# Two-layer network with cross-attention, sequence mixing, feed-forward and expert routing

A Trainium2 kernel in raw Bass, and a series of changes to it. Each change is traced through the code, then its result is given.

The kernel runs its stages in order on one core, each engine with its own program and the dependencies between engines carried by named semaphores. Stage D is a masked cross-attention over 64 batches, four per loop trip, with the first batches and the last ones written out around the loop. SP fills a four-slot ring with context and mask, the pool engine builds the block-diagonal queries `d_qb` and the mask operand `d_mb`, and PE forms scores in banks 0 to 3, transposes in banks 4 and 5, keys and averages in bank 6 and values in bank 7. DVE takes maxima, normalises and folds the averages into `d_aT`, while ACT evacuates keys and values and computes the exponentials. PE runs the scores of batch b + 1 beside the transposes of batch b and the averages of batch b - 1.

## The inputs

The reference program's inputs, by name, type and shape:

~~~text
x: float32 [64, 32, 128]
ctx_1024: float32 [64, 257, 128]
mask_Bx1xSxS2_bk1: bool [64, 1, 32, 257]
L0_xattn_Wk: float32 [128, 128]
L0_xattn_Wv: float32 [128, 128]
L0_xattn_bv: float32 [128]
L0_xattn_Wq: float32 [128, 128]
L0_xattn_bq: float32 [128]
L0_xattn_Wo: float32 [128, 128]
L0_xattn_bo: float32 [128]
L0_attn_w_in: float32 [256, 128]
L0_attn_b_in: float32 [256]
L0_attn_w_dt: float32 [128, 128]
L0_attn_b_dt: float32 [128]
L0_attn_A_log: float32 [128, 16]
L0_attn_w_B: float32 [16, 128]
L0_attn_b_B: float32 [16]
L0_attn_w_C: float32 [16, 128]
L0_attn_b_C: float32 [16]
L0_attn_D: float32 [128]
L0_attn_w_out: float32 [128, 128]
L0_attn_b_out: float32 [128]
L0_attn_gamma: float32 [128]
L0_attn_beta: float32 [128]
L0_ffn_w1: float32 [512, 128]
L0_ffn_conv_w: float32 [512, 1, 3]
L0_ffn_conv_b: float32 [512]
L0_ffn_w2: float32 [128, 512]
L1_xattn_w_q: float32 [128, 128]
L1_xattn_b_q: float32 [128]
L1_xattn_w_k: float32 [128, 128]
L1_xattn_b_k: float32 [128]
L1_xattn_w_v: float32 [128, 128]
L1_xattn_b_v: float32 [128]
L1_xattn_w_o: float32 [128, 128]
L1_xattn_b_o: float32 [128]
L1_attn_xp_mu: float32 [128]
L1_attn_xp_W1: float32 [160, 128]
L1_attn_xp_W2: float32 [128, 160]
L1_attn_x_bias: float32 [5, 128]
L1_attn_r_W: float32 [512, 128]
L1_attn_w_A: float32 [64, 128]
L1_attn_w_B: float32 [512, 64]
L1_attn_w_b: float32 [512]
L1_attn_k_W: float32 [512, 128]
L1_attn_v_W: float32 [128, 128]
L1_attn_g_A: float32 [64, 128]
L1_attn_g_B: float32 [128, 64]
L1_attn_g_b: float32 [128]
L1_attn_bonus: float32 [4, 128]
L1_attn_gn_w: float32 [128]
L1_attn_gn_b: float32 [128]
L1_attn_o_W: float32 [128, 128]
L1_ffn_router_w: float32 [128, 8]
L1_ffn_router_b: float32 [8]
L1_ffn_w1: float32 [8, 128, 1024]
L1_ffn_w2: float32 [8, 512, 128]
~~~

## The kernel

This version passes the check below. Parts that the changes do not touch are left out, as marked.

~~~python
from contextlib import ExitStack
import numpy as np
import concourse.bass as bass
from concourse import mybir
ALU = mybir.AluOpType
ACT = mybir.ActivationFunctionType
AX = mybir.AxisListType
F32 = mybir.dt.float32
BF16 = mybir.dt.bfloat16
U8 = mybir.dt.uint8
P = 128
B, S, D = 64, 32, 128
T = B * S
NT = T // P
CH = 512
NC = T // CH
TPC = CH // P
K2 = 257
K2P = 258
KW = 86
NSTATE = 16
HID = 512
NH, DK = 16, 8
RH = 4
NE = 8
EPS = 1e-5
MAGIC = 1.5 * 2.0 ** 23
NEG = -(2.0 ** 100)
WCOLS = [("wqT", 128), ("wk", 128), ("wvT", 128), ("woT", 128),
# ... lines 30 to 34 left out
VCOLS = [("bq", 1), ("bv", 1), ("bin", 2), ("bdt", 1), ("alog", 16), ("Dskip", 1),
# ... lines 36 to 38 left out
RCOLS = [("bo", 128), ("bout", 128), ("gamma", 128), ("beta", 128), ("xbo", 128),
         ("bB", 16), ("bC", 16), ("rb", 8)]
CCOLS = [("ident", 128), ("headsel", 128), ("heads", NH * 32), ("negsel", 128), ("levels", 5 * 64), ("expert", 9 * 128), ("evals", 8), ("ones", 32)]
def columns(cols):
    at, out = 0, {}
    for name, n in cols:
        out[name] = (at, n)
        at += n
    return out, at
WAT, WN = columns(WCOLS)
VAT, VN = columns(VCOLS)
RAT, RN = columns(RCOLS)
CAT, CN = columns(CCOLS)
LEVELS = [1, 2, 4, 8, 16]
def shape_constants():
# ... lines 54 to 57 left out
    c[:, at("headsel")] = (p[:, None] // DK % 4 == p[None, :] // S)
    c[:, at("heads")] = (p[:, None] // DK == np.arange(NH * S)[None, :] // S)
    c[:, at("negsel")] = np.where(p[:, None] % S == p[None, :] % S, NEG / 4, 0.0)
    c[:, at("levels")] = np.concatenate([p[:, None] // n == 2 * (np.arange(64)[None, :] // n) for n in LEVELS], 1)
# ... lines 62 to 68 left out
def build_program(nc, x_d, ctxn_d, ctxT_d, mask_d, w_d, v_d, r_d, c_d, we_d, out_d, stop="F"):
    with ExitStack() as ctx:
        def sb(name, shape, dt=F32):
            return ctx.enter_context(nc.sbuf_tensor(name, shape, dt))
        sems = {}
        def sem(name):
            if name not in sems:
                sems[name] = ctx.enter_context(nc.semaphore(name))
            return sems[name]
        psum = ctx.enter_context(nc.psum_tensor("psum", [P, 8 * CH], F32))
        bank = [psum[:, i * CH:(i + 1) * CH] for i in range(8)]
        def banks(i, n):
            return psum[:, i * CH:(i + n) * CH]
        W = sb("weights", [P, WN])
        V = sb("vectors", [P, VN])
        R = sb("rows", [P, RN])
        C = sb("constants", [P, CN])
# ... lines 86 to 94 left out
        AR = 28800
        arena = sb("arena", [P, AR])
        ring = sb("ring", [P, 4, 4 * 3 * D])
        RING_AT = AR - 4 * 4 * K2P
        ctxT_ring = [arena[:, RING_AT + j * 4 * K2P:RING_AT + (j + 1) * 4 * K2P] for j in range(4)]
        def w(name, lo=0, hi=None, rows=P):
            a, n = WAT[name]
            return W[0:rows, a + lo:a + (n if hi is None else hi)]
        def vec(name, j=0):
            return V[:, VAT[name][0] + j:VAT[name][0] + j + 1]
        def row(name):
            return R[:, RAT[name][0]:RAT[name][0] + RAT[name][1]]
        def const(name, lo=0, hi=None):
            a, n = CAT[name]
            return C[:, a + lo:a + (n if hi is None else hi)]
        ident = const("ident")
        class Room:
            def __init__(self, at=0):
                self.at = at
            def take(self, n, dt=F32):
                words = n if dt == F32 else (n + 1) // 2
                a = arena[:, self.at:self.at + words]
                self.at += words
                assert self.at <= AR, self.at
                return a if dt == F32 else a.bitcast(dt)
        chain = {"dve": 0, "act": 0, "pool": 0}
        def link(eng, name, ins):
            chain[name] += 1
            ins.then_inc(sem(name + "_chain"), 1)
            eng.wait_ge(sem(name + "_chain"), chain[name])
# ... lines 125 to 141 left out
        def ln_pool(pool, k):
            for c in range(NC):
                pool.wait_ge(sem("ln_var"), NC * k + c + 1)
                pool.tensor_tensor(ln_rstd[:, 4 * c:4 * c + 4], ln_var[:, 4 * c:4 * c + 4], neg_half[:, :],
                                   ALU.pow).then_inc(sem("ln_rstd"), 1)
        def ln_pe(pe, k, kt):
            for c in range(NC):
                pe.wait_ge(sem("ln_xn"), NC * k + c + 1)
                if c >= 2:
                    pe.wait_ge(sem("ln_T"), NC * kt + c - 1)
                for t in range(4):
                    ins = pe.transpose(bank[6 + c % 2][:, t * P:(t + 1) * P], xn_tok[:, 4 * c + t, :], ident)
                ins.then_inc(sem("ln_tr"), 1)
        def ln_act(act, kt):
            for c in range(NC):
                act.wait_ge(sem("ln_tr"), NC * kt + c + 1)
                act.activation(xnT[:, c * CH:(c + 1) * CH], bank[6 + c % 2][:, :], ACT.Copy)\
                   .then_inc(sem("ln_T"), 1)
        ra = Room()
        a_qT = ra.take(T)
        a_ctxn = [ring[:, j, :].rearrange("p (b k d) -> p b k d", b=4, k=3) for j in range(4)]
        a_ctxT = ctxT_ring
        a_qk = [ra.take(P) for _ in range(2)]
        a_nmax = [ra.take(1) for _ in range(2)]
# ... lines 166 to 172 left out
        def a_load(sp, j, g):
            sp.dma_start(a_ctxn[j][0:KW], ctxn_d[bass.ds(g, 1), :, :].rearrange("g p (b k d) -> p (g b) k d", b=4, k=3))\
              .then_inc(sem(f"a_ctx{j}"), 16)
            sp.dma_start(a_ctxT[j], ctxT_d[bass.ds(g, 1), :, :].rearrange("g p k -> p (g k)"))\
              .then_inc(sem(f"a_ctx{j}"), 16)
        def a_sp(sp):
            for j in range(4):
                a_load(sp, j, j)
            with sp.Fori(0, NT // 4 - 1) as r:
                i = r * 4
                for j in range(4):
                    sp.wait_ge(sem("a_pv"), i + j + 1)
                    a_load(sp, j, i + 4 + j)
        def a_pe(pe):
# ... lines 187 to 192 left out
            with pe.Fori(0, NT // 4) as r:
                i = r * 4
                for pair in (0, 2):
# ... lines 196 to 199 left out
                    for u in (0, 1):
# ... lines 201 to 203 left out
                        for b in range(4):
                            ins = pe.matmul(bank[u][32 * b:32 * b + 32, 0:K2], a_qk[u][:, 32 * b:32 * b + 32],
                                            a_ctxT[j][:, b * K2P:b * K2P + K2], start=True, stop=True)
                        ins.then_inc(sem("a_s"), 1)
                    for u in (0, 1):
# ... lines 209 to 229 left out
        def a_act(act):
            ln_act(act, 0)
            for c in range(NC):
                act.wait_ge(sem("a_qproj"), c + 1)
                act.activation(a_qT[:, c * CH:(c + 1) * CH], bank[c][:, :], ACT.Identity, bias=vec("bq"))\
                   .then_inc(sem("a_qT"), 1)
            with act.Fori(0, NT // 2) as r:
# ... lines 237 to 241 left out
                for u in (0, 1):
                    act.wait_ge(sem("a_max"), i + u + 1)
                    act.activation(a_p[u][:, 0:K2], bank[u][:, 0:K2], ACT.Exp, bias=a_nmax[u],
                                   accum_out=a_sum[u]).then_inc(sem("a_exp"), 1)
                for u in (0, 1):
# ... lines 247 to 249 left out
                for u in (0, 1):
                    act.wait_ge(sem("a_v"), i + u + 1)
                    act.activation(a_av[u], bank[6 + u][:, P:2 * P], ACT.Identity, bias=vec("bv"))\
                       .then_inc(sem("a_av"), 1)
        def a_pool(pool):
            ln_pool(pool, 0)
        def a_dve(dve):
            dve.wait_ge(sem("x_load"), 16)
            ln_dve(dve, 0, x_tok, lambda c: None)
            for u in (0, 1):
                ins = dve.memset(a_pn[u][:, K2:3 * KW], 0.0)
            link(dve, "dve", ins)
            dve.wait_ge(sem("row_load"), 16)
# ... lines 263 to 265 left out
            with dve.Fori(0, NT // 2) as r:
                i = r * 2
                for u in (0, 1):
                    dve.wait_ge(sem("a_s"), i + u + 1)
                    dve.tensor_reduce(a_nmax[u], bank[u][:, 0:K2], AX.X, ALU.max, negate=True)\
                       .then_inc(sem("a_max"), 1)
                for u in (0, 1):
                    dve.wait_ge(sem("a_exp"), i + u + 1)
                    dve.reciprocal(a_rs[u], a_sum[u]).then_inc(sem("a_rs"), 1)
                for u in (0, 1):
                    dve.wait_ge(sem("a_rs"), i + u + 1)
                    dve.tensor_scalar(a_pn[u][:, 0:K2], a_p[u][:, 0:K2], a_rs[u], None, ALU.mult)\
                       .then_inc(sem("a_pn"), 1)
                for u in (0, 1):
# ... lines 280 to 290 left out
        HT = T // 2
# ... lines 292 to 297 left out
        def steps(a):
            return a.rearrange("p (b s) -> p b s", s=S)
# ... lines 300 to 353 left out
        def b_act(act):
            ln_act(act, 1)
            for c in range(NC):
                act.wait_ge(sem("b_xsp"), c + 1)
                act.activation(b_xs[:, c * CH:(c + 1) * CH], bank[c], ACT.Identity, bias=vec("bin", 0))\
                   .then_inc(sem("b_xs"), 1)
                act.wait_ge(sem("b_zp"), c + 1)
                act.activation(b_z[:, c * CH:(c + 1) * CH], bank[4 + c % 2], ACT.Silu, bias=vec("bin", 1))\
                   .then_inc(sem("b_z"), 1)
            for c in range(NC):
                act.wait_ge(sem("b_relu"), c + 1)
                act.activation(b_t1[:, c * CH:(c + 1) * CH], bank[c], ACT.Abs, bias=vec("bdt"))\
                   .then_inc(sem("b_abs"), 1)
            act.activation(b_aexp, V[:, VAT["alog"][0]:VAT["alog"][0] + NSTATE], ACT.Exp)\
               .then_inc(sem("b_aexp"), 1)
            act.wait_ge(sem("b_abs"), NC)
            link(act, "act", act.activation(b_t2, b_t1, ACT.Exp, scale=-1.0))
            act.activation(b_t1, b_t2, ACT.Ln, bias=1.0).then_inc(sem("b_log1p"), 1)
            act.wait_ge(sem("b_dt"), 1)
            act.wait_ge(sem("b_azero"), 1)
# ... lines 374 to 378 left out
        def b_dve(dve):
# ... lines 380 to 383 left out
            for c in range(NC):
                dve.wait_ge(sem("b_dtp"), c + 1)
                dve.tensor_scalar(b_dt[:, c * CH:(c + 1) * CH], bank[c], vec("bdt"), 0.0, ALU.add, ALU.max)\
                   .then_inc(sem("b_relu"), 1)
            dve.wait_ge(sem("b_aexp"), 1)
# ... lines 389 to 391 left out
            dve.tensor_tensor(b_dtx, b_dt, b_xs, ALU.mult).then_inc(sem("b_dt"), 1)
            dve.tensor_scalar(b_y, b_xs, vec("Dskip"), None, ALU.mult).then_inc(sem("b_skip"), 1)
            dve.wait_ge(sem("b_dt"), 1)
            dve.wait_ge(sem("row_load"), 16)
# ... lines 396 to 460 left out
        def quant_scales(dve, at, n, which):
            m, s, d = c_m[:, at:at + n], c_s[:, at:at + n], c_dq[:, at:at + n]
            link(dve, "dve", dve.tensor_scalar(m, m, 1e-5, None, ALU.max))
            link(dve, "dve", dve.reciprocal(s, m))
            dve.tensor_scalar(d, m, 1.0 / 127.0, c_wmean[:, which:which + 1], ALU.mult, ALU.mult)
            link(dve, "dve", dve.tensor_scalar(s, s, 127.0, None, ALU.mult))
        def c_pool(pool):
            ln_pool(pool, 3)
        def c_dve(dve):
# ... lines 470 to 498 left out
            def conv(j):
                for n, (tap, lo) in enumerate(((0, 0), (2, 2))):
                    dve.wait_ge(sem("c_mid"), j + 1)
                    if n:
                        dve.wait_ge(sem("c_left"), j + 1)
                    dve.scalar_tensor_tensor(out=steps(c_t[j % 2]), in0=c_hp[j % 2][:, :, lo:lo + S],
                                             scalar=vec("convw", 3 * j + tap), in1=steps(c_t[j % 2]),
                                             op0=ALU.mult, op1=ALU.add)\
                       .then_inc(sem("c_right" if n else "c_left"), 1)
# ... lines 508 to 570 left out
            def to_tokens(tt):
                for j in range(4):
                    ins = pe.transpose(bank[tt % 4][:, j * P:(j + 1) * P], c_hs[j][:, tt * P:(tt + 1) * P], ident)
                ins.then_inc(sem("c_ht"), 1)
# ... lines 575 to 591 left out
                if tt + 4 < NT:
                    to_tokens(tt + 4)
        def c_act(act):
            for c in range(NC):
                act.wait_ge(sem("c_Rp"), c + 1)
                act.activation(c_R[:, c * CH:(c + 1) * CH], bank[4 + c % 2], ACT.Copy).then_inc(sem("c_R"), 1)
                act.wait_ge(sem("c_qt"), c + 1)
                act.activation(c_qT[:, c * CH:(c + 1) * CH], bank[6 + c % 2][:, 0:CH // 2].bitcast(BF16), ACT.Copy)\
                   .then_inc(sem("c_qT"), 1)
            def silu(j):
                act.wait_ge(sem("c_right"), j + 1)
                act.activation(c_hs[j], c_t[j % 2], ACT.Silu).then_inc(sem("c_hs"), 1)
            for j in range(4):
                if j >= 2:
                    silu(j - 2)
                    act.wait_ge(sem("c_hs"), j - 1)
                act.wait_ge(sem("c_hp"), 4 * j + 4)
                act.activation(steps(c_t[j % 2]), c_hp[j % 2][:, :, 1:S + 1], ACT.Identity,
                               scale=vec("convw", 3 * j + 1), bias=vec("convb", j)).then_inc(sem("c_mid"), 1)
            silu(2)
            silu(3)
            for g in range(NC):
                act.wait_ge(sem("c_scale2"), g + 1)
                for t in range(4):
                    tt = 4 * g + t
                    if g >= 1:
                        act.wait_ge(sem("c_q2"), tt - 3)
                    act.activation(c_q2f[t], bank[t], ACT.Copy, scale=c_s[:, NT + tt:NT + tt + 1], bias=MAGIC)\
                       .then_inc(sem("c_q2f"), 1)
                for t in range(4):
                    tt = 4 * g + t
                    act.wait_ge(sem("c_q2t"), tt + 1)
                    act.activation(c_q2T[t], bank[4 + tt % 2][:, 0:CH // 2].bitcast(BF16)
                                   .rearrange("p (k n) -> p k n", k=4), ACT.Copy).then_inc(sem("c_q2T"), 1)
        rd = Room()
        d_qT, d_aT = rd.take(T), rd.take(T)
        d_qb = [rd.take(4 * P) for _ in range(4)]
        d_mb = [rd.take(K2 + 1, BF16) for _ in range(4)]
        d_neg = rd.take(P, BF16)
        d_kT = [rd.take(K2P) for _ in range(2)]
        d_v = [rd.take(3 * P).rearrange("p (k n) -> p k n", k=3) for _ in range(2)]
        d_p = [rd.take(4 * K2P).rearrange("p (c k) -> p c k", c=4) for _ in range(2)]
        d_nmax = [rd.take(4) for _ in range(2)]
        d_sum = [rd.take(4) for _ in range(2)]
        d_rs = [rd.take(4) for _ in range(2)]
        d_pT = [rd.take(4 * 3 * P).rearrange("p (c k n) -> p c k n", c=4, k=3) for _ in range(2)]
        d_tmp = rd.take(P)
        d_msk = [rd.take(68).bitcast(U8) for _ in range(4)]
        d_keys = bank[6][:, P:P + K2P]
        assert rd.at <= RING_AT
        STEPS = B // 4 - 1
        def d_load(sp, j, r):
            sp.dma_start(ctxT_ring[j][:, 0:K2P],
                         ctxT_d[bass.ds(r, 1), :, j * K2P:(j + 1) * K2P].rearrange("g p k -> p (g k)"))\
              .then_inc(sem(f"d_ctx{j}"), 16)
            for c in range(4):
                sp.dma_start(d_msk[j][32 * c:32 * c + 32, 0:K2],
                             mask_d[bass.ds(4 * r + j, 1), :, :].rearrange("g s k -> s (g k)"))\
                  .then_inc(sem(f"d_ctx{j}"), 16)
        def d_sp(sp):
            sp.wait_ge(sem("x_done"), 2 * NC)
            for j in range(4):
                d_load(sp, j, 0)
            with sp.Fori(0, STEPS) as r:
                for j in range(4):
                    sp.wait_ge(sem("d_vp"), r * 4 + j + 1)
                    sp.wait_ge(sem("d_mb"), r * 4 + j + 1)
                    d_load(sp, j, r + 1)
        def d_pool(pool):
            ln_pool(pool, 4)
            pool.wait_ge(sem("ln_xn"), 5 * NC)
            pool.tensor_tensor(x_tok[:, :, :], x_tok[:, :, :],
                               row("xbo").unsqueeze(1).broadcast_to([P, NT, D]), ALU.add)\
                .then_inc(sem("d_xbo"), 1)
            pool.wait_ge(sem("d_qT"), NC)
            def operands(b, j, r):
                pool.wait_ge(sem(f"d_ctx{j}"), r * 80 + 80)
                pool.tensor_tensor(d_qb[j].rearrange("p (h s) -> p h s", h=NH),
                                   const("heads").rearrange("p (h s) -> p h s", h=NH),
                                   d_qT[:, bass.ds(b * S, S)].unsqueeze(1).broadcast_to([P, NH, S]),
                                   ALU.mult)
                pool.tensor_copy(d_mb[j][:, 0:K2], d_msk[j][:, 0:K2]).then_inc(sem("d_mb"), 1)
            operands(0, 0, 0)
            operands(1, 1, 0)
            operands(2, 2, 0)
            with pool.Fori(0, STEPS) as r:
                for j in range(4):
                    pool.wait_ge(sem("d_s"), r * 8 + 2 * j + 2)
                    operands(r * 4 + j + 3, (j + 3) % 4, r + (j + 3) // 4)
            pool.wait_ge(sem("d_s"), STEPS * 8 + 2)
            operands(STEPS * 4 + 3, 3, STEPS)
        def d_pe(pe):
            ln_pe(pe, 4, 2)
            for c in range(NC):
                pe.wait_ge(sem("ln_T"), 2 * NC + c + 1)
                pe.matmul(bank[c], w("xq"), xnT[:, c * CH:(c + 1) * CH], start=True, stop=True)\
                  .then_inc(sem("d_qp"), 1)
            pe.wait_ge(sem("d_neg"), 1)
            pe.wait_ge(sem("d_qT"), NC)
            def project_k(b, j, r, first=False):
                pe.wait_ge(sem(f"d_ctx{j}"), r * 80 + 80)
                if not first:
                    pe.wait_ge(sem("d_diag"), b - 1)
                pe.matmul(d_keys, w("xk"), ctxT_ring[j][:, 0:K2P], start=True, stop=True)\
                  .then_inc(sem("d_kp"), 1)
            def project_v(b, j, first=False):
                if not first:
                    pe.wait_ge(sem("d_v"), b)
                for k in range(3):
                    ins = pe.matmul(bank[7][0:KW, k * P:(k + 1) * P], ctxT_ring[j][:, k * KW:(k + 1) * KW],
                                    w("xv"), start=True, stop=True)
                ins.then_inc(sem("d_vp"), 1)
            def scores(b, j, half, first=False):
                if half == 0:
                    pe.wait_ge(sem("d_mb"), b + 1)
                    pe.wait_ge(sem("d_kT"), b + 1)
                if not first:
                    pe.wait_ge(sem("d_exp"), b * 2 - 1 + half)
                for c in (2 * half, 2 * half + 1):
                    pe.matmul(bank[c][:, 0:K2], d_qb[j][:, c * P:(c + 1) * P], d_kT[j % 2][:, 0:K2],
                              start=True, stop=False)
                    ins = pe.matmul(bank[c][:, 0:K2], d_neg, d_mb[j][:, 0:K2], start=False, stop=True)
                ins.then_inc(sem("d_s"), 1)
            def transposed(b, j, c):
                if c % 2 == 0:
                    pe.wait_ge(sem("d_pn"), b * 2 + 1 + c // 2)
                if c >= 2:
                    pe.wait_ge(sem(("d_pTv", "d_pTa")[c % 2]), b * 2 + 1)
                for k in range(3):
                    ins = pe.transpose(bank[4 + c % 2][0:KW, k * P:(k + 1) * P],
                                       d_p[j % 2][:, c, k * KW:(k + 1) * KW], ident)
                ins.then_inc(sem("d_t"), 1)
            def averages(b, j, last=False):
                if not last:
                    pe.wait_ge(sem("d_kT"), b + 3)
                pe.wait_ge(sem("d_v"), b + 1)
                pe.wait_ge(sem("d_pTv"), b * 2 + 2)
                pe.wait_ge(sem("d_pTa"), b * 2 + 2)
                pe.wait_ge(sem("d_diag"), b + 1)
                for k in range(3):
                    for c in range(4):
                        ins = pe.matmul(bank[6][32 * c:32 * c + 32, 0:P], d_v[j % 2][0:KW, k, 32 * c:32 * c + 32],
                                        d_pT[j % 2][0:KW, c, k, :], start=(k == 0), stop=(k == 2))
                ins.then_inc(sem("d_pv"), 1)
            def step(b, j, r, left=3, first=False):
                n, jn = b + 1, (j + 1) % 4
                if left > 0:
                    scores(n, jn, 0)
                if not first:
                    averages(b - 1, j - 1, last=(left == 0))
                transposed(b, j, 0)
                transposed(b, j, 1)
                if left > 0:
                    scores(n, jn, 1)
                if left > 1:
                    project_k(b + 2, (j + 2) % 4, r + (j + 2) // 4)
                if left > 0:
                    project_v(n, jn)
                transposed(b, j, 2)
                transposed(b, j, 3)
            project_k(0, 0, 0, first=True)
            project_v(0, 0, first=True)
            scores(0, 0, 0, first=True)
            scores(0, 0, 1, first=True)
            project_k(1, 1, 0, first=True)
            step(0, 0, 0, first=True)
            with pe.Fori(0, STEPS) as r:
                for j in range(1, 5):
                    step(r * 4 + j, j, r)
            for j in range(1, 4):
                step(STEPS * 4 + j, j, STEPS, left=3 - j)
            averages(B - 1, 3, last=True)
            pe.wait_ge(sem("d_aT"), B)
            for c in range(NC):
                for t in range(4):
                    tt = 4 * c + t
                    ins = pe.matmul(bank[c][:, t * P:(t + 1) * P], d_aT[:, tt * P:(tt + 1) * P], w("xo"),
                                    start=True, stop=True)
                ins.then_inc(sem("d_out"), 1)
        def d_act(act):
            ln_act(act, 2)
            def keys(b, j):
                act.wait_ge(sem("d_kp"), b + 1)
                act.activation(d_kT[j % 2], d_keys, ACT.Identity, bias=vec("xbk")).then_inc(sem("d_kT"), 1)
            def values(b, j):
                act.wait_ge(sem("d_vp"), b + 1)
                act.activation(d_v[j % 2][0:KW], bank[7][0:KW, 0:3 * P].rearrange("p (k n) -> p k n", k=3), ACT.Copy)\
                   .then_inc(sem("d_v"), 1)
            def exps(b, j, half):
                act.wait_ge(sem("d_max"), b * 2 + 1 + half)
                for c in (2 * half, 2 * half + 1):
                    ins = act.activation(d_p[j % 2][:, c, 0:K2], bank[c][:, 0:K2], ACT.Exp,
                                         bias=d_nmax[j % 2][:, c:c + 1], accum_out=d_sum[j % 2][:, c:c + 1])
                ins.then_inc(sem("d_exp"), 1)
            def out_of_bank_5(b, j, c):
                act.wait_ge(sem("d_t"), b * 4 + c + 1)
                act.activation(d_pT[j % 2][0:KW, c], bank[5][0:KW, 0:3 * P].rearrange("p (k n) -> p k n", k=3), ACT.Copy)\
                   .then_inc(sem("d_pTa"), 1)
            def step(b, j, left=3):
                jn = (j + 1) % 4
                if left > 0:
                    exps(b + 1, jn, 0)
                out_of_bank_5(b, j, 1)
                if left > 1:
                    keys(b + 2, (j + 2) % 4)
                if left > 0:
                    exps(b + 1, jn, 1)
                    values(b + 1, jn)
                out_of_bank_5(b, j, 3)
            keys(0, 0)
            values(0, 0)
            exps(0, 0, 0)
            exps(0, 0, 1)
            keys(1, 1)
            step(0, 0)
            with act.Fori(0, STEPS) as r:
                for j in range(1, 5):
                    step(r * 4 + j, j)
            for j in range(1, 4):
                step(STEPS * 4 + j, j, left=3 - j)
        def d_dve(dve):
            ln_dve(dve, 4, x_tok, lambda c: dve.wait_ge(sem("x_done"), NC + c + 1))
            dve.tensor_copy(d_neg, const("negsel")).then_inc(sem("d_neg"), 1)
            for u in range(2):
                ins = dve.memset(d_p[u][:, :, K2], 0.0)
            link(dve, "dve", ins)
            for c in range(NC):
                dve.wait_ge(sem("d_qp"), c + 1)
                dve.tensor_scalar(d_qT[:, c * CH:(c + 1) * CH], bank[c], vec("xbq"), float(DK) ** -0.5,
                                  ALU.add, ALU.mult).then_inc(sem("d_qT"), 1)
            def maxima(b, j, half):
                dve.wait_ge(sem("d_s"), b * 2 + 1 + half)
                cs = slice(2 * half, 2 * half + 2)
                dve.tensor_reduce(d_nmax[j % 2][:, cs],
                                  banks(2 * half, 2).rearrange("p (c k) -> p c k", c=2)[:, :, 0:K2],
                                  AX.X, ALU.max, negate=True).then_inc(sem("d_max"), 1)
            def normalised(b, j, half):
                cs = slice(2 * half, 2 * half + 2)
                dve.wait_ge(sem("d_exp"), b * 2 + 1 + half)
                dve.reciprocal(d_rs[j % 2][:, cs], d_sum[j % 2][:, cs]).then_inc(sem("d_rs"), 1)
                dve.wait_ge(sem("d_rs"), b * 2 + 1 + half)
                for c in (2 * half, 2 * half + 1):
                    ins = dve.tensor_scalar(d_p[j % 2][:, c, 0:K2], d_p[j % 2][:, c, 0:K2],
                                            d_rs[j % 2][:, c:c + 1], None, ALU.mult)
                ins.then_inc(sem("d_pn"), 1)
            def out_of_bank_4(b, j, c):
                dve.wait_ge(sem("d_t"), b * 4 + c + 1)
                dve.tensor_copy(d_pT[j % 2][0:KW, c], bank[4][0:KW, 0:3 * P].rearrange("p (k n) -> p k n", k=3))\
                   .then_inc(sem("d_pTv"), 1)
            def own_blocks(b):
                dve.wait_ge(sem("d_pv"), b + 1)
                dve.scalar_tensor_tensor(out=d_tmp, in0=bank[6][:, 0:P], scalar=vec("xbv"), in1=const("headsel"),
                                         op0=ALU.add, op1=ALU.mult).then_inc(sem("d_diag"), 1)
            def folded(b):
                dve.wait_ge(sem("d_diag"), b + 2)
                dve.tensor_reduce(d_aT[:, bass.ds(b * S, S)], d_tmp.rearrange("p (h s) -> p s h", h=4),
                                  AX.X, ALU.add).then_inc(sem("d_aT"), 1)
            def step(b, j, first=False, last=False):
                jn = (j + 1) % 4
                if not last:
                    maxima(b + 1, jn, 0)
                if not first:
                    own_blocks(b - 1)
                out_of_bank_4(b, j, 0)
                if not first:
                    folded(b - 1)
                if not last:
                    maxima(b + 1, jn, 1)
                    normalised(b + 1, jn, 0)
                out_of_bank_4(b, j, 2)
                if not last:
                    normalised(b + 1, jn, 1)
            dve.nop().then_inc(sem("d_diag"), 1)
            maxima(0, 0, 0)
            maxima(0, 0, 1)
            normalised(0, 0, 0)
            normalised(0, 0, 1)
            step(0, 0, first=True)
            with dve.Fori(0, STEPS) as r:
                for j in range(1, 5):
                    step(r * 4 + j, j)
            for j in range(1, 4):
                step(STEPS * 4 + j, j, last=(j == 3))
            own_blocks(B - 1)
            folded(B - 1)
# ... lines 877 to 893 left out
        MIX = ("r", "w", "k", "v", "g")
# ... lines 895 to 916 left out
        def chunk(a, c):
            return a[:, c * CH:(c + 1) * CH]
        def head_chunk(a, h, c):
            return a[:, h * T + c * CH:h * T + (c + 1) * CH]
        def sides(a, n):
            return a.rearrange("p (b s n) -> p b s n", s=2, n=n)
# ... lines 923 to 943 left out
        def e_pe(pe):
            ln_pe(pe, 5, 3)
            o = [0]
            def product(lhsT, rhs, m=P):
                if o[0] >= 6:
                    e, n = out_count[o[0] - 6]
                    pe.wait_ge(sem("e_left_" + e), n)
                ins = pe.matmul(bank[2 + o[0] % 6][0:m, :], lhsT, rhs, start=True, stop=True)
                ins.then_inc(sem("e_out"), 1)
                o[0] += 1
# ... lines 954 to 962 left out
            def mixing(q):
                c, n = units[q]
                if q >= 2:
                    pe.wait_ge(sem("e_m"), q - 1)
                if n < 4:
                    rows = slice(32 * n, 32 * n + 32)
                    pe.matmul(bank[q % 2], W[rows, WAT["rW2Ta"][0]:WAT["rW2Ta"][0] + P], chunk(e_xlA, c)[rows, :],
                              start=True, stop=True).then_inc(sem("e_x5"), 1)
                else:
                    pe.matmul(bank[q % 2], w("rW2Tb", rows=32), chunk(e_xlB, c)[0:32, :],
                              start=True, stop=True).then_inc(sem("e_x5"), 1)
# ... lines 974 to 1008 left out
            for c in range(NC):
                pe.matmul(bank[4 + c], zeros[:, 0:P], zeros[:, :], start=True, stop=False, skip_group_check=True)
            pe.wait_ge(sem("e_dg"), 1)
            def decayed(m):
# ... lines 1013 to 1023 left out
            def outputs(m):
                l, h = jobs[m]
                pe.wait_ge(sem("e_at"), m + 1)
                for g in range(NT):
                    out = sides(banks(4, 4)[32 * h:32 * h + 32, g * P:(g + 1) * P], LEVELS[l])[:, :, 1, :]
                    ins = pe.matmul(out, e_vt[:, g * P + 32 * h:g * P + 32 * h + 32],
                                    e_at[m % 2][:, g * 64:(g + 1) * 64],
                                    start=False, stop=(l == len(LEVELS) - 1), skip_group_check=True)
                ins.then_inc(sem("e_o"), 1)
            for m in range(len(jobs)):
# ... lines 1034 to 1052 left out
        def e_act(act):
# ... lines 1054 to 1058 left out
            for o, (q, kind, h, e) in enumerate(outs):
# ... lines 1060 to 1068 left out
                elif kind == "w":
                    act.activation(head_chunk(e_e, h, c), src, ACT.Exp, bias=vec("wb", h))\
                       .then_inc(sem("e_left_act"), 1)
                else:
                    act.activation(chunk(e_sg, c), src, ACT.Identity, bias=vec("gb")).then_inc(sem("e_left_act"), 1)
            act.wait_ge(sem("e_left_act"), seen["act"])
            for h in range(RH):
# ... lines 1076 to 1080 left out
            for c in range(NC):
                act.wait_ge(sem("ln_tr"), 4 * NC + c + 1)
                act.activation(chunk(e_w, c), bank[6 + c % 2], ACT.Identity, scale=vec("gnw"), bias=vec("gnb"))\
                   .then_inc(sem("ln_T"), 1)
        def e_dve(dve):
# ... lines 1086 to 1091 left out
            for c in range(NC):
                if c >= 2:
                    dve.wait_ge(sem("e_xlp"), c - 1)
                dve.scalar_tensor_tensor(out=e_xi[c % 2], in0=chunk(e_delta, c), scalar=vec("mu"),
                                         in1=chunk(xnT, c), op0=ALU.mult, op1=ALU.add).then_inc(sem("e_xm"), 1)
            dve.wait_ge(sem("e_xlp"), NC)
            last_out = {q: o for o, (q, kind, _, _) in enumerate(outs) if kind not in ("w", "g")}
            def evacuate(q):
                for o, (q2, kind, h, e) in enumerate(outs):
                    if q2 != q or e != "dve":
                        continue
                    c = units[q][0]
                    dve.wait_ge(sem("e_out"), o + 1)
                    dst = head_chunk(e_k, h, c) if kind == "k" else chunk(e_vT, c)
                    dve.tensor_copy(dst, bank[2 + o % 6]).then_inc(sem("e_left_dve"), 1)
            for q, (c, n) in enumerate(units):
                dve.wait_ge(sem("e_x5"), q + 1)
                if q >= 2:
                    dve.wait_ge(sem("e_out"), last_out[q - 2] + 1)
                dve.scalar_tensor_tensor(out=e_xi[q % 2], in0=bank[q % 2], scalar=vec("xbias", n),
                                         in1=chunk(e_delta, c), op0=ALU.add, op1=ALU.mult).then_inc(sem("e_m"), 1)
                dve.wait_ge(sem("e_m"), q + 1)
# ... lines 1114 to 1120 left out
            for h in range(RH):
                if h >= 2:
                    dve.wait_ge(sem("e_diag"), h - 1)
                dve.scalar_tensor_tensor(out=e_ruk[h % 2], in0=e_r[:, h * T:(h + 1) * T], scalar=vec("bonus", h),
                                         in1=e_k[:, h * T:(h + 1) * T], op0=ALU.mult, op1=ALU.mult)\
                   .then_inc(sem("e_ruk"), 1)
# ... lines 1127 to 1169 left out
        JOBS = 5
        TURNS = NE // 2
        def over_experts(a):
            return a.unsqueeze(2).broadcast_to([P, NT, NE])
        def f_sp(sp):
            sp.wait_ge(sem("e_o"), len(LEVELS) * RH)
            for s in range(2):
                sp.dma_start(ring[:, s, :], we_d[s, :, :]).then_inc(sem(f"f_w{s}"), 16)
            with sp.Fori(0, TURNS - 1) as r:
                for s in range(2):
                    sp.wait_ge(sem("f_y"), r * 8 + 4 * s + 4)
                    sp.dma_start(ring[:, s, :], we_d[bass.ds(r * 2 + 2 + s, 1), :, :]
                                 .rearrange("e p n -> p (e n)")).then_inc(sem(f"f_w{s}"), 16)
        def f_pool(pool):
            ln_pool(pool, 7)
        def f_pe(pe):
# ... lines 1186 to 1193 left out
            for c in range(NC):
                pe.matmul(bank[4 + c], zeros[:, 0:P], zeros[:, :], start=True, stop=False, skip_group_check=True)
            pe.wait_ge(sem("f_ind"), 1)
            for tt in range(NT):
# ... lines 1198 to 1200 left out
            def token_mask(e, c, pair):
                pe.matmul(bank[2 * pair], f_sel[:, bass.ds(e * P, P)], chunk(f_indT, c), start=True, stop=True)\
                  .then_inc(sem("f_bc"), 1)
            def hidden(u, v, c, slot, j, pair):
                m = u * JOBS + 1 + j
                pe.wait_ge(sem("f_left"), m)
                weights = ring[:, slot, :]
                pe.matmul(bank[2 * pair], weights[:, j * P:(j + 1) * P], f_xe[v % 2], start=True, stop=True)\
                  .then_inc(sem("f_A"), 1)
                pe.matmul(bank[2 * pair + 1], weights[:, HID + j * P:HID + (j + 1) * P], f_xe[v % 2],
                          start=True, stop=True).then_inc(sem("f_G"), 1)
            def down(u, c, slot, j, last=False):
                pe.wait_ge(sem("f_left"), u * JOBS + 3 + j)
                for t in range(4):
                    ins = pe.matmul(bank[4 + c][:, t * P:(t + 1) * P], f_h[j][:, t * P:(t + 1) * P],
                                    ring[:, slot, 2 * HID + j * P:2 * HID + (j + 1) * P],
                                    start=False, stop=(j == 3), skip_group_check=True)
                if j == 3:
                    ins.then_inc(sem("f_y"), 1)
# ... lines 1220 to 1235 left out
        def f_act(act):
            ln_act(act, 5)
            act.wait_ge(sem("f_rel"), 1)
            act.activation(f_ex, f_lg, ACT.Exp).then_inc(sem("f_ex"), 1)
            with act.Fori(0, TURNS * 4) as r:
                for v in range(2):
                    for j in range(4):
                        act.wait_ge(sem("f_A"), r * 8 + 4 * v + j + 1)
                        act.activation(f_sa[j], bank[2 * ((v * JOBS + 1 + j) % 2)], ACT.Silu)\
                           .then_inc(sem("f_sa"), 1)
# ... lines 1246 to 1266 left out
            def tokens(count, c, v, pair):
                dve.wait_ge(sem("f_bc"), count)
                dve.tensor_tensor(f_xe[v % 2], bank[2 * pair], chunk(xnT, c), ALU.mult).then_inc(sem("f_left"), 1)
# ... lines 1270 to 1290 left out
        def run(eng, name):
            for s in stages:
                f = programs.get(f"{s.lower()}_{name}")
                if f is not None:
                    f(eng)
        block = ctx.enter_context(nc.Block())
        @block.sync
        def _(sp):
            sp.dma_start(x_tok[:, :, :], x_d.rearrange("(t p) d -> p t d", p=P)).then_inc(sem("x_load"), 16)
            sp.dma_start(C[:, :], c_d).then_inc(sem("c_load"), 16)
            sp.dma_start(V[:, :], v_d).then_inc(sem("w_load"), 16)
            sp.dma_start(R[:, :], r_d.broadcast_to([P, RN])).then_inc(sem("row_load"), 16)
            sp.dma_start(W[:, 0:512], w_d[:, 0:512]).then_inc(sem("w_load"), 16)
            sp.dma_start(W[:, 512:WN], w_d[:, 512:WN]).then_inc(sem("w_load"), 16)
            run(sp, "sp")
            sp.wait_ge(sem("a_x"), NT + 1)
            sp.wait_ge(sem("x_done"), NC * (len(stages) - 1))
            sp.dma_start(out_d.rearrange("(t p) d -> p t d", p=P), x_tok[:, :, :]).then_inc(sem("stored"), 16)
            sp.wait_ge(sem("stored"), 16)
        @block.tensor
        def _(pe):
            pe.wait_ge(sem("c_load"), 16)
            pe.wait_ge(sem("w_load"), 48)
            run(pe, "pe")
        @block.scalar
        def _(act):
            act.wait_ge(sem("w_load"), 48)
            run(act, "act")
        @block.vector
        def _(dve):
            dve.memset(neg_half[:, :], -0.5).then_inc(sem("half"), 1)
            run(dve, "dve")
        @block.gpsimd
        def _(pool):
            pool.wait_ge(sem("half"), 1)
            run(pool, "pool")
def packed(cols, rows, parts):
    at, n = columns(cols)
    out = np.zeros((rows, n), np.float32)
    for name, a in parts.items():
        lo, k = at[name]
        out[:a.shape[0], lo:lo + k] = a
    assert set(parts) == {c for c, _ in cols}
    return out
def arranged(i):
    g = {k: np.asarray(v) for k, v in i.items()}
    col = lambda a, n=1: a.reshape(n, P).T
    W = packed(WCOLS, P, {
# ... lines 1339 to 1341 left out
        "w1T": g["L0_ffn_w1"].T, "w2T": g["L0_ffn_w2"].T.reshape(4, P, D).transpose(1, 0, 2).reshape(P, 512),
        "xq": g["L1_xattn_w_q"], "xk": g["L1_xattn_w_k"], "xv": g["L1_xattn_w_v"], "xo": g["L1_xattn_w_o"],
        "rW1T": g["L1_attn_xp_W1"].T, "rW2Ta": g["L1_attn_xp_W2"].T[0:128], "rW2Tb": g["L1_attn_xp_W2"].T[128:160],
        "rrT": g["L1_attn_r_W"].T, "rwAT": g["L1_attn_w_A"].T, "rwBT": g["L1_attn_w_B"].T,
        "rkT": g["L1_attn_k_W"].T, "rvT": g["L1_attn_v_W"].T, "rgAT": g["L1_attn_g_A"].T,
        "rgBT": g["L1_attn_g_B"].T, "roT": g["L1_attn_o_W"].T, "router": g["L1_ffn_router_w"]})
    V = packed(VCOLS, P, {
# ... lines 1349 to 1351 left out
        "convb": col(g["L0_ffn_conv_b"], 4),
        "xbq": col(g["L1_xattn_b_q"]), "xbk": col(g["L1_xattn_b_k"]), "xbv": col(g["L1_xattn_b_v"]),
        "mu": col(g["L1_attn_xp_mu"]), "xbias": g["L1_attn_x_bias"].T, "wb": col(g["L1_attn_w_b"], 4),
        "gb": col(g["L1_attn_g_b"]), "bonus": g["L1_attn_bonus"].T, "gnw": col(g["L1_attn_gn_w"]),
        "gnb": col(g["L1_attn_gn_b"])})
    R = packed(RCOLS, 1, {n: g[k].reshape(1, -1) for n, k in (
        ("bo", "L0_xattn_bo"), ("bout", "L0_attn_b_out"), ("gamma", "L0_attn_gamma"), ("beta", "L0_attn_beta"),
        ("xbo", "L1_xattn_b_o"), ("bB", "L0_attn_b_B"), ("bC", "L0_attn_b_C"), ("rb", "L1_ffn_router_b"))})
    ctxn = np.zeros((B, 3 * KW, D), np.float32)
    ctxn[:, 0:K2] = g["ctx_1024"]
    ctxT = ctxn.reshape(NT, 4, K2P, D).transpose(0, 3, 1, 2).reshape(NT, D, 4 * K2P)
    ctxn = ctxn.reshape(NT, 4, 3, KW, D).transpose(0, 3, 1, 2, 4).reshape(NT, KW, 4 * 3 * D)
    return {
        "x": g["x"].reshape(T, D), "ctxn": ctxn, "ctxT": ctxT,
        "mask": g["mask_Bx1xSxS2_bk1"].reshape(B, S, K2),
        "w": W, "v": V, "r": R, "c": shape_constants(),
        "we": np.concatenate([g["L1_ffn_w1"], g["L1_ffn_w2"].reshape(NE, 4, P, D).transpose(0, 2, 1, 3)
                              .reshape(NE, P, HID)], 2)}
def kernel(**inputs):
    import concourse.bacc as bacc
    from concourse.bass_utils import run_bass_kernel_spmd
    nc = bacc.Bacc("TRN2", target_bir_lowering=False, num_devices=1)
    arrays, args = {}, []
    for name, a in arranged(inputs).items():
        a = np.ascontiguousarray(a)
        arrays[f"in_{name}"] = a
        args.append(nc.dram_tensor(f"in_{name}", a.shape, mybir.dt.from_np(a.dtype), kind="ExternalInput").ap())
    args.append(nc.dram_tensor("out", (T, D), F32, kind="ExternalOutput").ap())
# ... lines 1380 to 1383 left out
~~~

## The check

Each version is built for the chip and then run in the instruction-level simulator with its race detector on. The run must end, and the outputs must be finite and agree with the reference within bounds. A version can fail by a data race (a PSUM bank conflict among them), a semaphore race, a deadlock, NaN or inf, wrong values, a read of memory that it has not written, or a refusal by the build. The simulator fills memory that was never written with NaN and refuses most reads of bytes that still belong to an earlier tile.

## Change 1, to the kernel above

~~~diff
--- before.py
+++ after.py
@@ -625,8 +625,8 @@
                                    .rearrange("p (k n) -> p k n", k=4), ACT.Copy).then_inc(sem("c_q2T"), 1)
         rd = Room()
         d_qT, d_aT = rd.take(T), rd.take(T)
-        d_qb = [rd.take(4 * P) for _ in range(4)]
-        d_mb = [rd.take(K2 + 1, BF16) for _ in range(4)]
+        d_qb = [rd.take(4 * P) for _ in range(2)]
+        d_mb = [rd.take(K2 + 1, BF16) for _ in range(2)]
         d_neg = rd.take(P, BF16)
         d_kT = [rd.take(K2P) for _ in range(2)]
         d_v = [rd.take(3 * P).rearrange("p (k n) -> p k n", k=3) for _ in range(2)]
@@ -666,20 +666,20 @@
             pool.wait_ge(sem("d_qT"), NC)
             def operands(b, j, r):
                 pool.wait_ge(sem(f"d_ctx{j}"), r * 80 + 80)
-                pool.tensor_tensor(d_qb[j].rearrange("p (h s) -> p h s", h=NH),
+                pool.tensor_tensor(d_qb[j % 2].rearrange("p (h s) -> p h s", h=NH),
                                    const("heads").rearrange("p (h s) -> p h s", h=NH),
                                    d_qT[:, bass.ds(b * S, S)].unsqueeze(1).broadcast_to([P, NH, S]),
                                    ALU.mult)
-                pool.tensor_copy(d_mb[j][:, 0:K2], d_msk[j][:, 0:K2]).then_inc(sem("d_mb"), 1)
+                pool.tensor_copy(d_mb[j % 2][:, 0:K2], d_msk[j][:, 0:K2]).then_inc(sem("d_mb"), 1)
             operands(0, 0, 0)
             operands(1, 1, 0)
-            operands(2, 2, 0)
             with pool.Fori(0, STEPS) as r:
                 for j in range(4):
                     pool.wait_ge(sem("d_s"), r * 8 + 2 * j + 2)
-                    operands(r * 4 + j + 3, (j + 3) % 4, r + (j + 3) // 4)
-            pool.wait_ge(sem("d_s"), STEPS * 8 + 2)
-            operands(STEPS * 4 + 3, 3, STEPS)
+                    operands(r * 4 + j + 2, (j + 2) % 4, r + (j + 2) // 4)
+            for j in range(2):
+                pool.wait_ge(sem("d_s"), STEPS * 8 + 2 * j + 2)
+                operands(STEPS * 4 + j + 2, j + 2, STEPS)
         def d_pe(pe):
             ln_pe(pe, 4, 2)
             for c in range(NC):
@@ -708,9 +708,9 @@
                 if not first:
                     pe.wait_ge(sem("d_exp"), b * 2 - 1 + half)
                 for c in (2 * half, 2 * half + 1):
-                    pe.matmul(bank[c][:, 0:K2], d_qb[j][:, c * P:(c + 1) * P], d_kT[j % 2][:, 0:K2],
+                    pe.matmul(bank[c][:, 0:K2], d_qb[j % 2][:, c * P:(c + 1) * P], d_kT[j % 2][:, 0:K2],
                               start=True, stop=False)
-                    ins = pe.matmul(bank[c][:, 0:K2], d_neg, d_mb[j][:, 0:K2], start=False, stop=True)
+                    ins = pe.matmul(bank[c][:, 0:K2], d_neg, d_mb[j % 2][:, 0:K2], start=False, stop=True)
                 ins.then_inc(sem("d_s"), 1)
             def transposed(b, j, c):
                 if c % 2 == 0:
~~~

The change cuts d_qb and d_mb from four slots to two, indexed by j % 2, and has the pool engine prepare operands two batches ahead instead of three. Two things are to be checked: whether each d_s wait before operands covers the last matmul that reads the d_qb and d_mb slot being overwritten, and whether the prologue, loop and tail prepare every batch once, with matching d_ctx and d_mb counts.

`scores` increments `d_s` once per half, on its last matmul, so batch b takes the count from 2b to 2b + 2. In the pool loop b is `r * 4 + j`, and the wait `r * 8 + 2 * j + 2` equals 2b + 2. The `operands` call behind it writes batch b + 2 into slot (j + 2) % 4 % 2, which is b's slot. The Trainium skill (TensorE: Matmul & The Clock Gate) states that matmuls complete in program order, so at that count all eight matmuls of batch b have read the slot.

The prologue prepares batches 0 and 1, 15 trips of four prepare 2 to 61, and the tail prepares 62 and 63 behind counts 122 and 124. That gives 64 increments of `d_mb`, in the order in which `scores` waits for b + 1.

Each `d_load` adds 16 + 4 * 16 = 80 to its `d_ctx`. The index `r + (j + 2) // 4` is the round of batch b + 2, and the tail's 1280 is met by 16 loads. `operands` for b + 2 needs `scores(b, j, 1)`, which PE issues two steps before the scores of b + 2, so no circle forms.

Verdict: it passes the check.

Result: the version passed the check.

## Change 2, on top of change 1

~~~diff
--- before.py
+++ after.py
@@ -772,7 +772,7 @@
             ln_act(act, 2)
             def keys(b, j):
                 act.wait_ge(sem("d_kp"), b + 1)
-                act.activation(d_kT[j % 2], d_keys, ACT.Identity, bias=vec("xbk")).then_inc(sem("d_kT"), 1)
+                act.activation(d_kT[j % 2], bank[7][:, 0:K2P], ACT.Identity, bias=vec("xbk")).then_inc(sem("d_kT"), 1)
             def values(b, j):
                 act.wait_ge(sem("d_vp"), b + 1)
                 act.activation(d_v[j % 2][0:KW], bank[7][0:KW, 0:3 * P].rearrange("p (k n) -> p k n", k=3), ACT.Copy)\
@@ -792,12 +792,12 @@
                 if left > 0:
                     exps(b + 1, jn, 0)
                 out_of_bank_5(b, j, 1)
-                if left > 1:
-                    keys(b + 2, (j + 2) % 4)
                 if left > 0:
                     exps(b + 1, jn, 1)
                     values(b + 1, jn)
                 out_of_bank_5(b, j, 3)
+                if left > 1:
+                    keys(b + 2, (j + 2) % 4)
             keys(0, 0)
             values(0, 0)
             exps(0, 0, 0)
~~~

The change makes keys read bank[7][:, 0:K2P] instead of d_keys, and moves the keys call to the end of the ACT step. Two things are to be checked: whether the region keys reads holds the product that project_k signals through d_kp, and whether PE's waits on d_kT in scores and averages can be met with keys after out_of_bank_5(b, j, 3).

`project_k` still writes `d_keys`, which is `bank[6][:, P:P + K2P]`, and increments `d_kp` there. `keys` waits for `d_kp` and now reads `bank[7][:, 0:K2P]` on all 128 partitions. What PE writes in bank 7 for the batches is `project_v`: three matmuls on partitions 0 to 85, columns 0 to 383, signalled by `d_vp`. For batch 0 PE issues `project_k(0, 0, 0, first=True)` and then `project_v(0, 0, first=True)`, which skips its `d_v` wait. `keys(0, 0)` is released at `d_kp` 1, after the bank 6 matmul alone. Nothing orders its read against the three bank 7 writes that follow on PE.

The moved call does not block PE. `scores` for b + 1 and `averages` for b - 1, both in step b, need `d_kT` at b + 2, which is `keys` for b + 1. ACT reaches it at the end of step b - 1, after `out_of_bank_5`, and `project_k` and the last transposes of that step stand earlier on PE.

The Trainium skill (PSUM — Partial Sum Buffer) forbids two engines in one bank and quadrant at once. ACT's first stage D read after `ln_act` therefore collides with PE in bank 7, and the bytes it copies are not the keys.

Verdict: it fails with a data race.

Result: the version failed with a data race.

~~~text
PsumBankConflict: PSUM bank conflict (core 0): Activation READ(psum) and the earlier PE WRITE(psum) both use PSUM bank 7, partitions 0-31, and nothing orders them: the earlier instruction is PE instruction #809 and engine Activation is only synchronized with PE instructions through #806. Two engines may not access one 2048-byte PSUM bank within the same 32-partition quadrant at the same time, reads included and whether or not their bytes overlap (here partitions 0-85 on PE and 0-127 on Activation): the bank is one single-ported RAM per partition and the hardware does not arbitrate. On trn2 the NEFF runs to completion and NRT reports TRAINIUM_NC_ERROR_TYPE_PSUM_COLLISION (NRT_EXEC_COMPLETED_WITH_ERR, code 1004), a colliding read can return corrupted data and a colliding Activation or DVE write is mostly dropped; measured for every pairing of a PE write, an Activation read or write and a DVE read or write in one block, clean across quadrants and across banks. Order the two with a semaphore wait, or put them on different banks. (neuron-cc's scheduler fences such pairs, in a pass concourse does not run; Tile serializes the accesses to each PSUM bank.)
[cut]
~~~

## Change 3, on top of change 1

~~~diff
--- before.py
+++ after.py
@@ -792,10 +792,11 @@
                 if left > 0:
                     exps(b + 1, jn, 0)
                 out_of_bank_5(b, j, 1)
+                if left > 0:
+                    exps(b + 1, jn, 1)
                 if left > 1:
                     keys(b + 2, (j + 2) % 4)
                 if left > 0:
-                    exps(b + 1, jn, 1)
                     values(b + 1, jn)
                 out_of_bank_5(b, j, 3)
             keys(0, 0)
~~~

The change moves exps(b + 1, jn, 1) ahead of keys(b + 2, (j + 2) % 4) in the ACT step. Two things are to be checked: whether the d_max count that exps waits for can be reached without the keys call that now follows it, and whether averages still writes bank 6 only after keys has read d_keys there.

`exps(b + 1, jn, 1)` waits for `d_max` at 2b + 4, given by DVE's `maxima(b + 1, jn, 1)`, which waits for `d_s` at 2b + 4 from `scores(n, jn, 1)`. In PE's step b that call stands before `project_k`. Ahead of it, `scores(n, jn, 0)` and `averages` for b - 1 both ask for `d_kT` at b + 2, which is `keys` for b + 1, run by ACT before step b. The half-1 scores ask for `d_exp` at 2b + 2, batch b's exponentials. On DVE, `own_blocks`, `out_of_bank_4(b, j, 0)` and `folded` need from PE only averages of b - 1 and transposes of b. None of these needs the `keys` for b + 2 that now follows.

`keys` still increments `d_kT` once per batch, in batch order, after reading `d_keys` in bank 6. `averages` for b waits for `d_kT` at b + 3, so `keys` for b + 2 has left the bank. Batch 61 waits for 64, the final count, which also covers the two later calls with `last=True`. In the other direction, `project_k` for b + 2 waits for `d_diag` at b + 1, the count of `own_blocks` for b - 1.

Verdict: it passes the check.

Result: the version passed the check.
